# A change to a kernel

A Trainium2 kernel in Tile for eight cores. Each change is traced through the code before it is run; then its result is given, and at the end why.

## The inputs

From the reference program:

~~~python
kernel_name = 'mk_macaron_d1_jaxref_r8_08ded8'
~~~

The reference program's inputs, by name, type and shape, before any split over the cores:

~~~text
L0_attn_x: bfloat16 [8, 512, 256]
L0_attn_w_q: bfloat16 [256, 2048]
L0_attn_w_kv: bfloat16 [256, 1024]
L0_attn_w_dense: bfloat16 [2048, 256]
L0_ffn_sim_matrix: bfloat16 [256, 16]
L0_ffn_gates: bfloat16 [16]
L0_ffn_q_proj: bfloat16 [16, 256, 128]
L0_ffn_k_proj: bfloat16 [16, 256, 128]
L0_ffn_v_proj: bfloat16 [16, 256, 128]
L0_ffn_o_proj: bfloat16 [16, 128, 256]
~~~

## The kernel

This version passes the check below.

~~~python
from concourse import mybir, bass
from concourse.libnrt import PhysicalAddress, get_dma_mask_from_physical, logical_to_physical_core_id
F32 = mybir.dt.float32
BF = mybir.dt.bfloat16
FP16 = mybir.dt.float16
FR = mybir.dt.float32r
A = mybir.ActivationFunctionType
OP = mybir.AluOpType
AX = mybir.AxisListType
P = 128
T = 4
C = 256
E = 16
H = 128
S = 512
GROUPS = 4
HPG = 4
HEADS = 16
EPS = 1e-5
SCALE = 128.0 ** -0.5
NEG = -1.0e30
NX = 6
POOL_E = ((1, 2, 4, 6, 8, 10, 13, 15), (1, 3, 5, 7, 9, 12, 14), (1, 3, 5, 7, 10, 12), (1, 3, 5, 7, 10, 12))
LN2 = 0.6931471805599453
def input_shard_spec():
    return {"L0_attn_x": (("core_a", "core_b", "hbm"), None, None)}
def kernel(tc, ins, outs):
    nc = tc.nc
    x_in = ins["L0_attn_x"]
    out = outs[0]
    with tc.sbuf_pool(name="const", bufs=1) as cp, tc.sbuf_pool(name="work", bufs=1) as wp, tc.sbuf_pool(name="rot", bufs=2) as rp, tc.psum_pool(name="ps", bufs=1) as pp, tc.tile_pool(name="dr", bufs=1, space=bass.MemoryType.DRAM) as dp:
        TAGS = {"U": 2, "B": 2, "C": 2, "D": 2}
        def ps(shape=(P, 512), dt=F32, name="ps", tag="C"):
            return pp.tile(list(shape), dt, name=name, tag=tag, bufs=TAGS[tag])
        x0 = cp.tile([P, T, C], BF, name="x0")
        nc.sync.dma_start(out=x0[:], in_=x_in[0].rearrange("(t p) c -> p t c", p=P))
        sim = cp.tile([P, 2, E], BF, name="sim")
        nc.scalar.dma_start(out=sim[:], in_=ins["L0_ffn_sim_matrix"][:, :].rearrange("(p t) e -> p t e", t=2))
        gat = cp.tile([P, E], BF, name="gat")
        nc.scalar.dma_start(out=gat[:], in_=ins["L0_ffn_gates"][:].partition_broadcast(P))
        W = cp.tile([P, 3, E, 2, H], BF, name="W", tag="sh")
        for c4 in range(4):
            for j, n in enumerate("qkv"):
                src = ins[f"L0_ffn_{n}_proj"][c4 * 4:(c4 + 1) * 4].rearrange("e (p t) h -> p e t h", t=2)
                nc.sync.dma_start(out=W[:, j, c4 * 4:(c4 + 1) * 4], in_=src)
        O = cp.tile([P, E, C], BF, name="O")
        nc.sync.dma_start(out=O[:], in_=ins["L0_ffn_o_proj"][:, :, :].rearrange("e h c -> h e c"))
        Wq = cp.tile([P, 2, HEADS * H], BF, name="Wq")
        nc.sync.dma_start(out=Wq[:], in_=ins["L0_attn_w_q"][:, :].rearrange("(p t) e -> p t e", t=2))
        Wkv = cp.tile([P, 2, 2 * GROUPS * H], BF, name="Wkv")
        nc.sync.dma_start(out=Wkv[:], in_=ins["L0_attn_w_kv"][:, :].rearrange("(p t) e -> p t e", t=2))
        Wd = cp.tile([P, HEADS, C], BF, name="Wd")
        nc.sync.dma_start(out=Wd[:], in_=ins["L0_attn_w_dense"][:, :].rearrange("(h d) c -> d h c", d=P))
        nc.scalar.preload_act_table_set("natural_log_exp_and_others")
        idf = cp.tile([P, P], F32, name="idf")
        nc.gpsimd.memset(idf[:], 0.0)
        nc.gpsimd.affine_select(idf[:], idf[:], pattern=[[1, P]], compare_op=OP.not_equal, fill=1.0, base=0, channel_multiplier=-1)
        idb = cp.tile([P, P], BF, name="idb")
        nc.gpsimd.tensor_copy(idb[:], idf[:])
        idh = cp.tile([P, P], FP16, name="idh")
        nc.gpsimd.tensor_copy(idh[:], idf[:])
        maskn = cp.tile([P, P], BF, name="maskn")
        nc.gpsimd.memset(maskn[:], 0.0)
        nc.gpsimd.affine_select(maskn[:], maskn[:], pattern=[[-1, P]], compare_op=OP.is_ge, fill=NEG, base=0, channel_multiplier=1)
        ones = cp.tile([P, P], F32, name="ones")
        nc.gpsimd.memset(ones[:], 1.0)
        oneb = cp.tile([P, 1], BF, name="oneb")
        nc.gpsimd.memset(oneb[:], 1.0)
        b10 = cp.tile([P, 1], F32, name="b10")
        nc.gpsimd.memset(b10[:], 10.0 * LN2)
        epsb = cp.tile([P, 1], F32, name="epsb")
        nc.gpsimd.memset(epsb[:], EPS)
        sel = cp.tile([E, 6, P], FP16, name="sel")
        nc.gpsimd.memset(sel[:], 0.0)
        nc.gpsimd.affine_select(sel[:], sel[:], pattern=[[-1, 6], [0, P]], compare_op=OP.not_equal, fill=1.0, base=0, channel_multiplier=1)
        def bc_t(ap, n):
            return ap.unsqueeze(1).to_broadcast([P, n, E])
        def bc_e(ap, n):
            return ap.unsqueeze(2).to_broadcast([P, n, E])
        def ln_moments(src, nm, tiles):
            n = len(tiles)
            mv = wp.tile([P, n, 2], F32, name=f"mv_{nm}")
            for k, i in enumerate(tiles):
                st = rp.tile([P, 6], F32, name=f"st_{nm}", tag="bnst", bufs=4)
                nc.vector.bn_stats(st[:], src[:, i, :])
                nc.vector.bn_aggr(mv[:, k, :], st[:])
            return mv
        def ln_scales(mv, nm, n):
            vv = wp.tile([P, 2, n], F32, name=f"vv_{nm}")
            nc.vector.tensor_scalar(vv[:, 0, :], mv[:, :, 1], EPS, None, OP.add)
            rv = wp.tile([P, n], F32, name=f"rv_{nm}")
            nc.vector.reciprocal(rv[:], vv[:, 0, :])
            nc.vector.scalar_tensor_tensor(rv[:], mv[:, :, 1], float(C), rv[:], OP.mult, OP.mult)
            nc.vector.tensor_scalar(vv[:, 1, :], rv[:], 1e-24, float(2.0 ** 50), OP.max, OP.mult)
            ee = wp.tile([P, 2, n], F32, name=f"ee_{nm}")
            nc.scalar.activation(ee[:], vv[:], A.Ln)
            nc.scalar.activation(ee[:], ee[:], A.Exp, scale=-0.5)
            return ee
        def route_steps(raw, mv, ee, nm, first, n):
            r2 = wp.tile([P, n, E], F32, name=f"r2_{nm}")
            if first:
                for i in range(n):
                    nc.vector.scalar_tensor_tensor(r2[:, i, :], simst[:, 1, :], mv[:, i, 0:1], raw[:, i, :], OP.mult, OP.subtract)
                nc.vector.tensor_tensor(r2[:], r2[:], bc_t(isim[:], n), OP.mult)
            else:
                nc.vector.scalar_tensor_tensor(r2[:], raw, -1.0, bc_t(isim[:], n), OP.mult, OP.mult)
            if nm == "a0":
                finish_sig()
            f = wp.tile([P, n], F32, name=f"f_{nm}")
            if first:
                nc.vector.scalar_tensor_tensor(f[:], ee[:, 1, :], -float(2.0 ** 25), ee[:, 0, :], OP.mult, OP.mult)
            else:
                nc.vector.tensor_scalar(f[:], ee[:, 1, :], -float(2.0 ** 25), None, OP.mult)
            L = wp.tile([P, n, E], F32, name=f"L_{nm}")
            for i in range(n):
                nc.vector.scalar_tensor_tensor(L[:, i, :], r2[:, i, :], f[:, i:i + 1], sig[:], OP.mult, OP.subtract)
            top = wp.tile([P, n, 8], F32, name=f"top_{nm}")
            for i in range(n):
                nc.vector.max(top[:, i, :], L[:, i, :])
            mp = wp.tile([P, n], F32, name=f"mp_{nm}")
            nc.vector.tensor_scalar(mp[:], top[:, :, 0], 0.0, None, OP.max)
            G = wp.tile([P, n, E], F32, name=f"G_{nm}")
            nc.vector.scalar_tensor_tensor(G[:], L[:], 0.0, bc_e(mp[:], n), OP.max, OP.subtract)
            w = wp.tile([P, n, E], F32, name=f"w_{nm}")
            nc.scalar.activation(w[:], G[:], A.Exp)
            yield
            ina = wp.tile([P, n], F32, name=f"ina_{nm}")
            nc.vector.tensor_scalar(ina[:], top[:, :, 0], 0.0, None, OP.is_le)
            fb = wp.tile([P, n, E], F32, name=f"fb_{nm}")
            nc.vector.memset(top[:, :, 2:8], 3.0e38)
            for i in range(n):
                nc.vector.match_replace(fb[:, i, :], in_to_replace=top[:, i, :], in_values=L[:, i, :], imm_value=1.0e38)
            nc.vector.scalar_tensor_tensor(fb[:], fb[:], 1.0e38, bc_e(ina[:], n), OP.is_equal, OP.mult)
            nc.vector.scalar_tensor_tensor(w[:], L[:], 0.0, w[:], OP.is_gt, OP.mult)
            nc.vector.tensor_tensor(w[:], w[:], fb[:], OP.max)
            rs = wp.tile([P, n], F32, name=f"rs_{nm}")
            nc.vector.tensor_reduce(rs[:], w[:], axis=AX.X, op=OP.add)
            nc.vector.reciprocal(rs[:], rs[:])
            yield w, rs
        x0T = wp.tile([P, 2, S], BF, name="x0T")
        raw1 = [None, None]
        def x0_turn(p, tag):
            pt = ps((P, 2, 2, P), BF, name="x0T_ps", tag=tag)
            for u in range(2):
                for t in range(2):
                    nc.tensor.transpose(pt[:, t, u, :], x0[:, 2 * p + u, t::2], idb[:])
            return pt
        def x0_copy(p, pt):
            nc.scalar.copy(x0T[:, :, p * 256:(p + 1) * 256], pt[:].rearrange("p t u k -> p t (u k)"))
        def x0_raw(p, tag):
            raw1[p] = r = ps((P, 2, E), F32, name="raw1", tag=tag)
            for u in range(2):
                i = 2 * p + u
                for t in range(2):
                    nc.tensor.matmul(r[:, u, :], lhsT=x0T[:, t, i * P:(i + 1) * P], rhs=sim[:, t, :], start=(t == 0), stop=(t == 1))
        ET = mybir.EngineType
        ms = tc.manual_schedule(engines={ET.PE, ET.Activation, ET.DVE})
        ms.__enter__()
        simf = cp.tile([P, 2, 2, E], F32, name="simf")
        nc.vector.tensor_tensor(simf[:, :, 0, :], sim[:], sim[:], OP.mult)
        nc.vector.tensor_copy(simf[:, :, 1, :], sim[:])
        pt0 = x0_turn(0, "C")
        cs_ps = ps(name="cs_ps", tag="D")
        for t in range(2):
            nc.tensor.matmul(cs_ps[:, 0:2 * E], lhsT=ones[:], rhs=simf[:, t].rearrange("p a e -> p (a e)"), start=(t == 0), stop=(t == 1))
        x0_copy(0, pt0)
        x0_raw(0, "C")
        pt1 = x0_turn(1, "D")
        mv0 = ln_moments(x0, "a0", (0, 1))
        simst = cp.tile([P, 2, E], F32, name="simst")
        nc.vector.tensor_scalar(simst[:, 0, :], cs_ps[:, 0:E], 1e-24, None, OP.max)
        nc.vector.tensor_copy(simst[:, 1, :], cs_ps[:, E:2 * E])
        isim = cp.tile([P, E], F32, name="isim")
        nc.scalar.activation(isim[:], simst[:, 0, :], A.Ln, scale=float(2.0 ** 20))
        nc.scalar.activation(isim[:], isim[:], A.Exp, scale=-0.5, bias=b10[:])
        sig = cp.tile([P, E], F32, name="sig")
        def scales0():
            ee = ln_scales(mv0, "a0", 2)
            nc.vector.tensor_scalar(sig[:], gat[:], -1.0, 80.0, OP.mult, OP.min)
            nc.scalar.activation(sig[:], sig[:], A.Exp)
            nc.scalar.copy(x0T[:, :, 256:512], pt1[:].rearrange("p t u k -> p t (u k)"))
            return ee
        def finish_sig():
            nc.vector.tensor_scalar(sig[:], sig[:], 1.0, None, OP.add)
            nc.vector.reciprocal(sig[:], sig[:])
        st1 = [(mv0, scales0()), None]
        wr1 = wp.tile([P, T, E], F32, name="wr1")
        wm1 = wp.tile([P, T, E], F32, name="wm1")
        wn1 = wp.tile([P, T, E], F32, name="wn1")
        def route1(p):
            mv, ee = st1[p]
            steps = route_steps(raw1[p][:], mv, ee, f"a{p}", True, 2)
            next(steps)
            yield
            w1, rs = next(steps)
            sl = slice(2 * p, 2 * p + 2)
            for u in range(2):
                nc.vector.tensor_scalar(wr1[:, 2 * p + u], w1[:, u], rs[:, u:u + 1], ee[:, 0, u:u + 1], OP.mult, OP.mult)
            yield
            nc.vector.scalar_tensor_tensor(wm1[:, sl], wr1[:, sl], -1.0, bc_e(mv[:, :, 0], 2), OP.mult, OP.mult)
            nc.vector.tensor_tensor(wn1[:, sl], w1[:], bc_e(rs[:], 2), OP.mult)
        ra = route1(0)
        next(ra)
        next(ra)
        csw_ps = ps(name="csw_ps")
        def csw_in(e4):
            for e in range(4 * e4, 4 * e4 + 4):
                for j in range(3):
                    for t in range(2):
                        nc.tensor.matmul(csw_ps[:, j * E + e:j * E + e + 1], lhsT=W[:, j, e, t, :], rhs=oneb[:], start=(t == 0), stop=(t == 1))
        f1 = wp.tile([P, 3072], F32, name="f1")
        acc = f1[:, 0:1536].rearrange("p (t c) -> p t c", t=T)
        accP = f1[:, 1536:3072].rearrange("p (t c) -> p t c", t=T)
        pool_first = [True] * T
        def qkv_unit(i, e, first):
            pt = ps((P, 3, H), F32, name="P_ps", tag="UBD"[e % 3] if i < 2 else "UB"[e % 2])
            for t in range(2):
                nc.tensor.matmul(pt[:], lhsT=x0T[:, t, i * P:(i + 1) * P], rhs=W[:, :, e, t, :], start=(t == 0), stop=(t == 1))
            pf = pt[:].rearrange("p j h -> p (j h)")
            ws = wr1[:, i, e:e + 1]
            if e in POOL_E[i]:
                if pool_first[i]:
                    nc.scalar.activation(accP[:, i, :], pf, A.Copy, scale=ws)
                    pool_first[i] = False
                else:
                    tmp = rp.tile([P, 3 * H], F32, name="tmpP", tag="tmpP", bufs=4)
                    nc.scalar.activation(tmp[:], pf, A.Copy, scale=ws)
                    nc.gpsimd.tensor_tensor(accP[:, i, :], accP[:, i, :], tmp[:], OP.add)
            elif first:
                nc.scalar.activation(acc[:, i, :], pf, A.Copy, scale=ws)
            else:
                nc.vector.scalar_tensor_tensor(acc[:, i, :], pf, ws, acc[:, i, :], OP.mult, OP.add)
        qT1 = wp.tile([P, S], F32, name="qT1")
        kT1 = wp.tile([P, S], F32, name="kT1")
        def mean_corr(i):
            cp_ = ps((P, 3 * H), F32, name="corr_ps", tag="CD"[i] if i < 2 else "U")
            nc.tensor.matmul(cp_[:], lhsT=wmT[:, i * P:(i + 1) * P], rhs=cswT[:], start=True, stop=True)
            return cp_
        def mean_first(p):
            for i in (2 * p, 2 * p + 1):
                nc.scalar.copy(accP[:, i, :], mean_corr(i)[:])
                pool_first[i] = False
        def qkv_finish(i):
            nc.vector.tensor_tensor(acc[:, i, :], accP[:, i, :], acc[:, i, :], OP.add)
            if i < 2:
                nc.vector.tensor_tensor(acc[:, i, :], mean_corr(i)[:], acc[:, i, :], OP.add)
            tp = ps((P, 2, P), F32, name="qkT_ps", tag="CD"[i] if i < 2 else "U")
            for j in range(2):
                nc.tensor.transpose(tp[:, j, :], acc[:, i, j * H:(j + 1) * H], idf[:])
            nc.scalar.copy(qT1[:, i * P:(i + 1) * P], tp[:, 0, :])
            nc.scalar.copy(kT1[:, i * P:(i + 1) * P], tp[:, 1, :])
        def softmax_rows(sc, L, pdst, nm, norm=True):
            mx = rp.tile([P, 1], F32, name=f"smx_{nm}", tag="smx", bufs=8)
            nc.vector.tensor_reduce(mx[:], sc[:, 0:L], axis=AX.X, op=OP.max)
            nc.vector.tensor_scalar(mx[:], mx[:], -SCALE, None, OP.mult)
            sm = rp.tile([P, 1], F32, name=f"ssm_{nm}", tag="ssm", bufs=8)
            nc.scalar.activation(pdst, sc[:, 0:L], A.Exp, bias=mx[:], scale=SCALE, accum_out=sm[:])
            nc.vector.reciprocal(sm[:], sm[:])
            if norm:
                nc.vector.tensor_scalar(pdst, pdst, sm[:], None, OP.mult)
            return sm
        aoT1 = wp.tile([P, S], FP16, name="aoT1")
        V1 = wp.tile([P, T, H], FP16, name="V1")
        rs1 = wp.tile([P, T], F32, name="rs1")
        def ffn1_attn(i):
            L = (i + 1) * P
            tag = "CD"[i] if i < 2 else "U"
            nc.vector.tensor_copy(V1[:, i, :], acc[:, i, 2 * H:3 * H])
            sc = ps(name="sc1", tag=tag)
            if i:
                nc.tensor.matmul(sc[:, 0:i * P], lhsT=qT1[:, i * P:(i + 1) * P], rhs=kT1[:, 0:i * P], start=True, stop=True)
            nc.tensor.matmul(sc[:, i * P:L], lhsT=qT1[:, i * P:(i + 1) * P], rhs=kT1[:, i * P:L], start=True, stop=False)
            nc.tensor.matmul(sc[:, i * P:L], lhsT=idb[:], rhs=maskn[:], start=False, stop=True)
            pr = rp.tile([P, S], FP16, name="pr1", tag="pr1", bufs=2)
            rs = softmax_rows(sc, L, pr[:, 0:L], "f1", norm=False)
            nc.vector.tensor_scalar(rs1[:, i:i + 1], rs[:], 0.5, None, OP.mult)
            yield
            ptp = ps((P, T, P), FP16, name="PT1_ps", tag=tag)
            for j in range(i + 1):
                nc.tensor.transpose(ptp[:, j, :], pr[:, j * P:(j + 1) * P], idh[:])
            pts = rp.tile([P, T, P], FP16, name="PT1", tag="PT1", bufs=2)
            nc.scalar.copy(pts[:, 0:i + 1, :], ptp[:, 0:i + 1, :])
            yield
            ao = ps((P, P), F32, name="ao1", tag=tag)
            for j in range(i + 1):
                nc.tensor.matmul(ao[:], lhsT=V1[:, j, :], rhs=pts[:, j, :], start=(j == 0), stop=(j == i))
            nc.scalar.copy(aoT1[:, i * P:(i + 1) * P], ao[:])
        x1 = wp.tile([P, T, C], F32, name="x1")
        wT = wp.tile([E, 4, 256], FP16, name="wT")
        wdr = [dp.tile([E, 256], FP16, name=f"wdr{k}") for k in range(4)]
        def spread(k, wsrc, tag, e0, eng):
            if k not in spreads:
                spreads[k] = wp.tile([P, E, 256], FP16, name=f"wbc{k}", tag=f"wbc{k % 2}")
            bc = spreads[k]
            wT_ps = ps((E, 256), F32, name="wT_ps", tag=tag)
            for u in range(2):
                nc.tensor.transpose(wT_ps[:, u * P:(u + 1) * P], wsrc[:, u, :], idf[:])
            (nc.vector.tensor_copy if k >= 2 else nc.scalar.copy)(wT[:, k, :], wT_ps[:])
            eng.dma_start(out=wdr[k][e0:E], in_=wT[e0:E, k, :])
            for ea, eb in ((e0, 6), (6, E)):
                if ea < eb:
                    eng.dma_start(out=bc[:, ea:eb], in_=wdr[k][ea:eb].partition_broadcast(P))
            for e in range(0, e0, 2):
                bp = ps((P, 2, 256), F32, name="wbc_ps", tag=tag)
                for u in range(2):
                    nc.tensor.matmul(bp[:, u, :], lhsT=sel[:, e + u, :], rhs=wT[:, k, :], start=True, stop=True)
                nc.scalar.copy(bc[:, e:e + 2, :], bp[:])
            return bc
        spreads = {}
        wbc1 = [None, None]
        def ffn1_o(i):
            op_ = ps((P, C), F32, name="o1_ps", tag="C" if i < 2 else "U")
            for q4 in range(4):
                wa = rp.tile([P, 4, P], FP16, name="wa1", tag="wa3", bufs=4)
                nc.vector.tensor_tensor(wa[:], aoT1[:, i * P:(i + 1) * P].unsqueeze(1).to_broadcast([P, 4, P]), wbc1[i // 2][:, 4 * q4:4 * q4 + 4, i % 2 * P:(i % 2 + 1) * P], OP.mult)
                for k in range(4):
                    e = 4 * q4 + k
                    nc.tensor.matmul(op_[:], lhsT=wa[:, k, :], rhs=O[:, e, :], start=(e == 0), stop=(e == E - 1))
                if q4 < 3:
                    yield
            nc.vector.scalar_tensor_tensor(x1[:, i, :], op_[:], rs1[:, i:i + 1], x0[:, i, :], OP.mult, OP.add)
            yield
        def g_qkv(p):
            for e in range(E):
                for i in (2 * p, 2 * p + 1):
                    qkv_unit(i, e, e == 0)
                    yield
        def g_chain(p):
            for i in (2 * p, 2 * p + 1):
                qkv_finish(i)
                yield
            if p == 0:
                for i in range(2):
                    for _ in ffn1_attn(i):
                        pass
                    yield
                return
            pair = [ffn1_attn(i) for i in (2, 3)]
            for _ in range(3):
                for a in pair:
                    next(a, None)
                yield
        def g_o(p):
            for i in (2 * p, 2 * p + 1):
                yield from ffn1_o(i)
        def run(*gens, drain=True):
            lists = [(g, n) for g, n in gens]
            total = max(n for _, n in lists)
            done = [0] * len(lists)
            for k in range(total):
                for q, (g, n) in enumerate(lists):
                    while done[q] * total < (k + 1) * n:
                        done[q] += 1
                        next(g, None)
            for g, _ in lists if drain else ():
                for _ in g:
                    pass
        def seq(*gens):
            for g in gens:
                yield from g
        wmT = wp.tile([E, S], FR, name="wmT")
        def wm_in(p):
            wmT_ps = ps((E, 2, P), F32, name="wmT_ps")
            for u in range(2):
                nc.tensor.transpose(wmT_ps[:, u, :], wm1[:, 2 * p + u, :], idf[:])
            nc.scalar.copy(wmT[:, p * 256:(p + 1) * 256], wmT_ps[:].rearrange("p u k -> p (u k)"))
        q0 = g_qkv(0)
        def units(n):
            for _ in range(n):
                next(q0)
        units(6)
        csw_in(0)
        x0_raw(1, "C")
        ms.__exit__(None, None, None)
        tc.no_sync_barrier()
        with tc.manual_schedule(engines={ET.PE}):
            units(2)
            mv1 = ln_moments(x0, "a1", (2, 3))
            st1[1] = (mv1, ln_scales(mv1, "a1", 2))
            units(4)
            rb = route1(1)
            next(rb)
            csw_in(1)
            units(2)
            next(rb)
            units(6)
            for r in (ra, rb):
                next(r, None)
            csw_in(2)
            units(2)
            wm_in(0)
            units(10)
            csw_in(3)
        csw = wp.tile([P, 3 * E], F32, name="csw")
        nc.scalar.copy(csw[:], csw_ps[:, 0:3 * E])
        cswT_ps = ps((E, 3 * H), F32, name="cswT_ps")
        for j in range(3):
            nc.tensor.transpose(cswT_ps[:, j * H:(j + 1) * H], csw[:, j * E:(j + 1) * E], idf[:])
        cswT = wp.tile([E, 3 * H], FR, name="cswT")
        nc.scalar.copy(cswT[:], cswT_ps[:])
        for p in range(2):
            wbc1[p] = spread(p, wn1[:, 2 * p:2 * p + 2], "C", 0, nc.sync)
        c0 = g_chain(0)
        next(c0)
        next(c0)
        wm_in(1)
        mean_first(1)
        q1 = g_qkv(1)
        run((c0, 2), (q1, 6), drain=False)
        run((q1, 12), (g_o(0), 8), drain=False)
        run((q1, 4), drain=False)
        xnT = wp.tile([P, 2, S], FP16, name="xnT")
        kT = wp.tile([P, GROUPS, S], FP16, name="kT")
        V = wp.tile([P, T, GROUPS, H + 1], FP16, name="V")
        nc.gpsimd.memset(V[:, :, :, H:H + 1], 1.0)
        ctxT = wp.tile([P, 2, HEADS, 256], FP16, name="ctxT")
        x2 = wp.tile([P, T, C], F32, name="x2")
        rsall = wp.tile([P, T, HEADS], F32, name="rsall")
        def attn_in(p, tag):
            tl = (2 * p, 2 * p + 1)
            mv2 = wp.tile([P, 2, 2], F32, name=f"mv_b{p}")
            rstd = wp.tile([P, 2], F32, name=f"rstd_b{p}")
            for u, i in enumerate(tl):
                st = rp.tile([P, 6], F32, name=f"st_b{p}", tag="bnst", bufs=4)
                nc.vector.bn_stats(st[:], x1[:, i, :])
                nc.vector.bn_aggr(mv2[:, u, :], st[:])
            nc.scalar.activation(rstd[:], mv2[:, :, 1], A.Ln, bias=epsb[:])
            nc.scalar.activation(rstd[:], rstd[:], A.Exp, scale=-0.5)
            pt = ps((P, 2, 2, P), FP16, name="xnT_ps", tag=tag)
            for u, i in enumerate(tl):
                xn = rp.tile([P, C], FP16, name="xn2", tag="xn2", bufs=2)
                nc.vector.tensor_scalar(xn[:], x1[:, i, :], mv2[:, u, 0:1], rstd[:, u:u + 1], OP.subtract, OP.mult)
                for t in range(2):
                    nc.tensor.transpose(pt[:, t, u, :], xn[:, t::2], idh[:])
            sl = slice(p * 256, (p + 1) * 256)
            nc.scalar.copy(xnT[:, :, sl], pt[:].rearrange("p t u k -> p t (u k)"))
            for g2 in range(GROUPS // 2):
                pt = ps((P, 2, 256), F32, name="k_ps", tag=tag)
                for u in range(2):
                    g = 2 * g2 + u
                    for t in range(2):
                        nc.tensor.matmul(pt[:, u, :], lhsT=Wkv[:, t, g * H:(g + 1) * H], rhs=xnT[:, t, sl], start=(t == 0), stop=(t == 1))
                nc.scalar.copy(kT[:, 2 * g2:2 * g2 + 2, sl], pt[:])
                yield
            for i in tl:
                pt = ps((P, GROUPS, H), F32, name="v_ps", tag=tag)
                for t in range(2):
                    nc.tensor.matmul(pt[:], lhsT=xnT[:, t, i * P:(i + 1) * P], rhs=Wkv[:, t, GROUPS * H:2 * GROUPS * H], start=(t == 0), stop=(t == 1))
                nc.vector.tensor_copy(V[:, i, :, 0:H], pt[:])
        class Heads:
            def __init__(self, p, h0):
                self.p, self.h0, self.g = p, h0, h0 // HPG
                self.sl = slice(p * 256, (p + 1) * 256)
            def q(self):
                qp = ps((P, 2, 256), F32, name="q_ps", tag="D")
                for u in range(2):
                    h = self.h0 + u
                    for t in range(2):
                        nc.tensor.matmul(qp[:, u, :], lhsT=Wq[:, t, h * H:(h + 1) * H], rhs=xnT[:, t, self.sl], start=(t == 0), stop=(t == 1))
                self.qh = rp.tile([P, 2, 256], FP16, name="qh", tag="qh", bufs=3)
                (nc.vector.tensor_copy if self.p else nc.scalar.copy)(self.qh[:], qp[:])
            def scores(self):
                nj = 2 * self.p + 2
                self.PT = PT = rp.tile([P, 4, 2, 256], FP16, name="PT", tag="PT", bufs=3)
                for j in range(nj):
                    sc = ps((P, 2, 256), F32, name="sc", tag="BBDB"[j] if self.p else "B")
                    q0 = 0 if j < nj - 1 else P
                    for u in range(2):
                        nc.tensor.matmul(sc[:, u, q0:], lhsT=kT[:, self.g, j * P:(j + 1) * P], rhs=self.qh[:, u, q0:], start=True, stop=True)
                    nc.scalar.activation(PT[:, j, :, q0:], sc[:, :, q0:], A.Exp, scale=SCALE)
                    if j >= nj - 2:
                        nc.gpsimd.affine_select(PT[:, j, :, q0:q0 + P], PT[:, j, :, q0:q0 + P], pattern=[[0, 2], [1, P]], compare_op=OP.is_ge, fill=0.0, base=0, channel_multiplier=-1)
            def av(self):
                h0 = self.h0
                self.ctx = rp.tile([P, 2, 2, H], FP16, name="ctx", tag="ctx", bufs=4)
                for u2 in range(2):
                    i = 2 * self.p + u2
                    av = ps((P, 2, H + 1), F32, name="av_ps", tag="C")
                    for u in range(2):
                        for j in range(i + 1):
                            nc.tensor.matmul(av[:, u, :], lhsT=self.PT[:, j, u, u2 * P:(u2 + 1) * P], rhs=V[:, j, self.g, :], start=(j == 0), stop=(j == i))
                    rs = rsall[:, i, h0:h0 + 2]
                    nc.vector.reciprocal(rs, av[:, :, H])
                    nc.vector.tensor_tensor(self.ctx[:, :, u2, :], av[:, :, 0:H], rs.unsqueeze(2).to_broadcast([P, 2, H]), OP.mult)
            def out(self):
                if self.p == 0 or self.h0 < HEADS - 4:
                    nc.sync.dma_start_transpose(out=ctxT[:, self.p, self.h0:self.h0 + 2, :].rearrange("d u (a k) -> d (u a) k", a=2), in_=self.ctx[:].rearrange("k u a d -> k (u a d)"))
                    return
                tp = ps((P, 2, 2, P), FP16, name="ctxT_ps", tag="D")
                for u2 in range(2):
                    for u in range(2):
                        nc.tensor.transpose(tp[:, u, u2, :], self.ctx[:, u, u2, :], idh[:])
                dst = ctxT[:, self.p, self.h0:self.h0 + 2, :]
                src = tp[:].rearrange("p u a k -> p u (a k)")
                nc.vector.tensor_copy(dst, src)
        def g_heads(p):
            hs = [Heads(p, h0) for h0 in range(0, HEADS, 2)]
            n = len(hs)
            for k in range(n + 3):
                if k < n:
                    hs[k].q()
                if 0 <= k - 1 < n:
                    hs[k - 1].scores()
                if 0 <= k - 2 < n:
                    hs[k - 2].av()
                if 0 <= k - 3 < n:
                    hs[k - 3].out()
                yield
        def dense_mm(i, tag="U", heads=range(HEADS), pt=None):
            if pt is None:
                pt = ps((P, C), F32, name="d_ps", tag=tag)
            for h in heads:
                nc.tensor.matmul(pt[:], lhsT=ctxT[:, i // 2, h, i % 2 * P:(i % 2 + 1) * P], rhs=Wd[:, h, :], start=(h == 0), stop=(h == HEADS - 1))
            return pt
        def dense_add(i, pt):
            nc.vector.tensor_tensor(x2[:, i, :], pt[:], x1[:, i, :], OP.add)
        def dense(i):
            dense_add(i, dense_mm(i))
        xhT = wp.tile([P, 2, S], FP16, name="xhT")
        xlT = wp.tile([P, 2, S], FP16, name="xlT")
        wbc = [None, None]
        def ffn2_route(p):
            tl = (2 * p, 2 * p + 1)
            mv3 = ln_moments(x2, f"c{p}", tl)
            ee3 = ln_scales(mv3, f"c{p}", 2)
            raw3 = ps((P, 2, E), F32, name="raw3", tag="U")
            pts = [ps((P, 2, 2, P), FP16, name="xhT_ps", tag="U"), ps((P, 2, 2, P), FP16, name="xlT_ps", tag="U")]
            sl = slice(p * 256, (p + 1) * 256)
            for u, i in enumerate(tl):
                xf = rp.tile([P, C], F32, name="xf3", tag="xf3", bufs=2)
                nc.vector.tensor_scalar(xf[:], x2[:, i, :], mv3[:, u, 0:1], ee3[:, 0, u:u + 1], OP.subtract, OP.mult)
                xh = rp.tile([P, C], FP16, name="xh3", tag="xh3", bufs=2)
                nc.scalar.copy(xh[:], xf[:])
                xl = rp.tile([P, C], FP16, name="xl3", tag="xl3", bufs=2)
                nc.vector.tensor_tensor(xl[:], xf[:], xh[:], OP.subtract)
                for t in range(2):
                    nc.tensor.transpose(pts[0][:, t, u, :], xh[:, t::2], idh[:])
                    nc.tensor.transpose(pts[1][:, t, u, :], xl[:, t::2], idh[:])
            nc.scalar.copy(xhT[:, :, sl], pts[0][:].rearrange("p t u k -> p t (u k)"))
            nc.vector.tensor_copy(xlT[:, :, sl], pts[1][:].rearrange("p t u k -> p t (u k)"))
            for u, i in enumerate(tl):
                n = 0
                for src in (xhT, xlT):
                    for t in range(2):
                        nc.tensor.matmul(raw3[:, u, :], lhsT=src[:, t, i * P:(i + 1) * P], rhs=sim[:, t, :], start=(n == 0), stop=(n == 3))
                        n += 1
            w3, rs3 = list(route_steps(raw3[:], mv3, ee3, f"c{p}", False, 2))[-1]
            nc.vector.tensor_tensor(w3[:], w3[:], bc_e(rs3[:], 2), OP.mult)
            wbc[p] = spread(2 + p, w3, "U", 6 if p else 0, nc.scalar)
        qT3 = wp.tile([P, S], FR, name="qT3")
        kT3 = wp.tile([P, S], FR, name="kT3")
        V3 = wp.tile([P, T, H], FP16, name="V3")
        def x_tile(p, e):
            X = rp.tile([P, 2, 256], FP16, name="X3", tag="X3", bufs=NX)
            x_fill(X, p, e)
            return X
        def x_fill(X, p, e):
            nc.vector.tensor_tensor(X[:], xhT[:, :, p * 256:(p + 1) * 256], wbc[p][:, e, :].unsqueeze(1).to_broadcast([P, 2, 256]), OP.mult)
        def ffn2_qkv(p, pre=(), late=0):
            rest = []
            def v_mm(e, X):
                for t in range(2):
                    for u in range(2):
                        nc.tensor.matmul(vp[:, u, :], lhsT=X[:, t, u * P:(u + 1) * P], rhs=W[:, 2, e, t, :], start=e == 0 and t == 0 and u == 0, stop=e == E - 1 and t == 1, skip_group_check=True)
            sl = slice(p * 256, (p + 1) * 256)
            qk = ps((P, 2, 256), F32, name="qk3_ps", tag="D" if p == 0 else "B")
            vp = ps((P, 2, H), F32, name="v3_ps", tag="D" if p == 0 else "B")
            for e in range(E):
                X = pre[e] if e < len(pre) else x_tile(p, e)
                for t in range(2):
                    st, sp = (e == 0 and t == 0), (e == E - 1 and t == 1)
                    for j in range(2):
                        nc.tensor.matmul(qk[:, j, :], lhsT=W[:, j, e, t, :], rhs=X[:, t, :], start=st and j == 0, stop=sp, skip_group_check=True)
                if e < E - late:
                    v_mm(e, X)
                else:
                    rest.append((e, X))
                yield
            nc.scalar.copy(qT3[:, sl], qk[:, 0, :])
            nc.vector.tensor_copy(kT3[:, sl], qk[:, 1, :])
            if late:
                yield
            for e, X in rest:
                v_mm(e, X)
            nc.scalar.copy(V3[:, 2 * p:2 * p + 2, :], vp[:])
            yield
        xo = wp.tile([P, T, C], BF, name="xo")
        def ffn2_out(i):
            p, u = i // 2, i % 2
            L = (i + 1) * P
            sc = ps(name="sc3")
            if i:
                nc.tensor.matmul(sc[:, 0:i * P], lhsT=qT3[:, i * P:(i + 1) * P], rhs=kT3[:, 0:i * P], start=True, stop=True)
            nc.tensor.matmul(sc[:, i * P:L], lhsT=qT3[:, i * P:(i + 1) * P], rhs=kT3[:, i * P:L], start=True, stop=False)
            nc.tensor.matmul(sc[:, i * P:L], lhsT=idb[:], rhs=maskn[:], start=False, stop=True)
            pr = rp.tile([P, S], FP16, name="pr3", tag="pr3", bufs=2)
            rs = softmax_rows(sc, L, pr[:, 0:L], "f3", norm=False)
            nc.vector.tensor_scalar(rs[:], rs[:], 0.5, None, OP.mult)
            yield
            ptp = ps((P, T, P), FP16, name="PT3_ps")
            for j in range(i + 1):
                nc.tensor.transpose(ptp[:, j, :], pr[:, j * P:(j + 1) * P], idh[:])
            pts = rp.tile([P, T, P], FP16, name="PT3", tag="PT3", bufs=2)
            nc.scalar.copy(pts[:, 0:i + 1, :], ptp[:, 0:i + 1, :])
            yield
            ao = ps((P, P), F32, name="ao3")
            for j in range(i + 1):
                nc.tensor.matmul(ao[:], lhsT=V3[:, j, :], rhs=pts[:, j, :], start=(j == 0), stop=(j == i))
            aoT = rp.tile([P, P], FP16, name="aoT3", tag="aoT3", bufs=2)
            nc.scalar.copy(aoT[:], ao[:])
            yield
            op_ = ps((P, C), F32, name="o3_ps", tag="U")
            for q4 in range(4):
                wa = rp.tile([P, 4, P], FP16, name="wa3", tag="wa3", bufs=4)
                nc.vector.tensor_tensor(wa[:], aoT[:].unsqueeze(1).to_broadcast([P, 4, P]), wbc[p][:, 4 * q4:4 * q4 + 4, u * P:(u + 1) * P], OP.mult)
                for k in range(4):
                    e = 4 * q4 + k
                    nc.tensor.matmul(op_[:], lhsT=wa[:, k, :], rhs=O[:, e, :], start=(e == 0), stop=(e == E - 1))
                if q4 == 1:
                    yield
            nc.vector.scalar_tensor_tensor(xo[:, i, :], op_[:], rs[:], x2[:, i, :], OP.mult, OP.add)
        def exact_attention():
            def head(g, hh):
                pt = ps(name="qx_ps")
                for t in range(2):
                    nc.tensor.matmul(pt[:], lhsT=Wq[:, t, bass.ds(g * (HPG * H) + hh * H, H)], rhs=xnT[:, t, :], start=(t == 0), stop=(t == 1))
                qh = rp.tile([P, 2, 256], FP16, name="qhx", tag="qh", bufs=3)
                qv = qh[:].rearrange("p a b -> p (a b)")
                nc.scalar.copy(qv, pt[:])
                for i in range(T):
                    L = (i + 1) * P
                    sc = ps(name="scx")
                    if i:
                        nc.tensor.matmul(sc[:, 0:i * P], lhsT=qv[:, i * P:(i + 1) * P], rhs=kT[:, bass.ds(g, 1), 0:i * P], start=True, stop=True)
                    nc.tensor.matmul(sc[:, i * P:L], lhsT=qv[:, i * P:(i + 1) * P], rhs=kT[:, bass.ds(g, 1), i * P:L], start=True, stop=False)
                    nc.tensor.matmul(sc[:, i * P:L], lhsT=idb[:], rhs=maskn[:], start=False, stop=True)
                    pr = rp.tile([P, S], FP16, name="prx", tag="pr3", bufs=2)
                    softmax_rows(sc, L, pr[:, 0:L], "x")
                    tp = ps((P, T, P), FP16, name="PTx_ps")
                    for j in range(i + 1):
                        nc.tensor.transpose(tp[:, j, :], pr[:, j * P:(j + 1) * P], idh[:])
                    pts = rp.tile([P, T, P], FP16, name="PTx", tag="PT3", bufs=2)
                    nc.scalar.copy(pts[:, 0:i + 1, :], tp[:, 0:i + 1, :])
                    ct = ps((P, P), F32, name="ctx_psx")
                    for j in range(i + 1):
                        nc.tensor.matmul(ct[:], lhsT=V[:, j, bass.ds(g, 1), 0:H], rhs=pts[:, j, :], start=(j == 0), stop=(j == i))
                    nc.vector.tensor_copy(ctxT[:, i // 2, bass.ds(g * HPG + hh, 1), i % 2 * P:(i % 2 + 1) * P], ct[:].unsqueeze(1))
            with tc.For_i(0, GROUPS) as g:
                with tc.For_i(0, HPG) as hh:
                    head(g, hh)
            with tc.For_i(0, 2) as p:
                with tc.For_i(0, 2) as u:
                    pt = ps((P, C), F32, name="dx_ps")
                    for h in range(HEADS):
                        nc.tensor.matmul(pt[:], lhsT=ctxT[:, bass.ds(p, 1), h, bass.ds(u * P, P)], rhs=Wd[:, h, :], start=(h == 0), stop=(h == HEADS - 1))
                    nc.vector.tensor_tensor(x2[:, bass.ds(2 * p + u, 1), :], pt[:].unsqueeze(1), x1[:, bass.ds(2 * p + u, 1), :], OP.add)
            ffn2_route(0)
            for e, X in enumerate(pre):
                x_fill(X, 0, e)
        a1 = wp.tile([P, T * HEADS], F32, name="rng1")
        a2 = wp.tile([P, 1], F32, name="rng2")
        fi = wp.tile([1, 1], mybir.dt.int32, name="rng")
        def range_rows():
            rv = rsall[:].rearrange("p t h -> p (t h)")
            nc.vector.tensor_scalar(a1[:], rv, 0.0, None, OP.is_gt)
            nc.vector.scalar_tensor_tensor(a1[:], rv, 256.0, a1[:], OP.is_le, OP.mult)
            nc.vector.tensor_reduce(a2[:], a1[:], axis=AX.X, op=OP.min)
        def range_count():
            fp = ps((1, 1), F32, name="rng_ps")
            nc.tensor.matmul(fp[:], lhsT=a2[:], rhs=ones[:, 0:1], start=True, stop=True)
            nc.vector.tensor_copy(fi[:], fp[:])
        def range_load():
            return nc.values_load(fi[0:1, 0:1], min_val=0, max_val=P)
        a0 = attn_in(0, "C")
        next(a0)
        run((q1, 10))
        c1 = g_chain(1)
        next(c1)
        next(c1)
        next(c1)
        next(c1)
        run((a0, 2))
        next(c1)
        g0 = g_heads(0)
        next(g0)
        run((g_o(1), 8), (g0, 3), drain=False)
        run((attn_in(1, "U"), 1))
        run((g0, 6))
        g1 = g_heads(1)
        next(g1)
        next(g1)
        dense(0)
        dense(1)
        ffn2_route(0)
        for _ in range(8):
            next(g1)
        with tc.block(), tc.manual_schedule(engines={ET.PE, ET.DVE}):
            early = range(HEADS - 2)
            d2 = dense_mm(2, "B", early)
            d3 = dense_mm(3, "B", early)
            range_rows()
            pre = [x_tile(0, e) for e in range(NX)]
            run((g1, 1))
            range_count()
            late = range(HEADS - 2, HEADS)
            dense_mm(2, "B", late, d2)
            dense_mm(3, "B", late, d3)
            good = range_load()
        with tc.If(good < P, preferred_fallthrough_block=True):
            exact_attention()
        dense_add(2, d2)
        dense_add(3, d3)
        q3 = ffn2_qkv(0, pre)
        for _ in range(NX):
            next(q3)
        ffn2_route(1)
        run((q3, 16 - NX))
        outs_ = [ffn2_out(i) for i in range(T)]
        def step(*tiles):
            for i in tiles:
                next(outs_[i], None)
                yield
        q3 = ffn2_qkv(1, late=4)
        first = step(0, 1, 0, 1, 0, 1)
        for k in range(E):
            next(q3)
            if k in (1, 3, 6, 8, 11, 13):
                next(first)
        next(q3)
        run((step(2, 3), 2))
        next(q3)
        run((step(0, 0, 2, 1, 3, 2, 1, 3, 2, 2, 3, 3), 12))
        every = cp.tile([P, T, 7, C], BF, name="every", tag="sh")
        with tc.collective(replica_groups=[list(range(8))], shared_outs=[every[:]], sems=T) as cc:
            recv = cc.sems
            for arm in tc.SwitchCoreId([ET.Pool, ET.SP], n=128):
                r = arm.logical % 8
                root = arm.logical - r
                if r == 0:
                    cc.wait_entry_barrier(synchronizes=[every[:]])
                    masks = [get_dma_mask_from_physical(logical_to_physical_core_id(root + k), logical_to_physical_core_id(root)) for k in range(1, 8)]
                    total = sum(bin(m).count("1") for m in masks)
                    for i in range(T):
                        nc.sync.dma_start(out=out[0, i * P:(i + 1) * P, :], in_=xo[:, i, :])
                        cc.wait_inc(recv[i], total, acquire=[every[:, i]])
                        nc.sync.dma_start(out=out[1:8, i * P:(i + 1) * P, :].rearrange("b p c -> p b c"), in_=every[:, i])
                else:
                    src = logical_to_physical_core_id(arm.logical)
                    dst = logical_to_physical_core_id(root)
                    pa = PhysicalAddress.from_phys(dst, node_id=arm.node_id_4)
                    for i in range(T):
                        cc.remote_dma(every[:, i, r - 1, :], xo[:, i, :], remote_sem=recv[i], pid=pa.pnc, routing_id=pa.rid, dma_engine_mask=get_dma_mask_from_physical(src, dst))
~~~

## The check

Each version is built for the chip and then run in the instruction-level simulator with its race detector on. The run must end, and the outputs must be finite and agree with the reference within bounds. A version can fail by a data race, a semaphore race, a deadlock, NaN or inf, wrong values, a read of memory that it has not written, or a refusal by the build. The simulator fills memory that was never written with NaN and refuses most reads of bytes that still belong to an earlier tile. Tile gives a tile its slot at its first write; tiles of one tag take their slots in the order in which the code first writes them, while other ready work may be reordered; a deadlock over slots is found when the kernel is built.

## Change 1, to the kernel above

~~~diff
--- before.py
+++ after.py
@@ -692,19 +692,25 @@
         dense(0)
         dense(1)
         ffn2_route(0)
-        for _ in range(8):
+        for _ in range(5):
             next(g1)
+        d2 = dense_mm(2, "U", range(4))
+        next(g1)
+        d3 = dense_mm(3, "U", range(4))
+        next(g1)
+        dense_mm(2, "U", range(4, 8), d2)
+        next(g1)
+        dense_mm(3, "U", range(4, 8), d3)
         with tc.block(), tc.manual_schedule(engines={ET.PE, ET.DVE}):
-            early = range(HEADS - 2)
-            d2 = dense_mm(2, "B", early)
-            d3 = dense_mm(3, "B", early)
+            dense_mm(2, "U", range(8, HEADS - 2), d2)
             range_rows()
-            pre = [x_tile(0, e) for e in range(NX)]
             run((g1, 1))
             range_count()
+            dense_mm(3, "U", range(8, HEADS - 2), d3)
+            pre = [x_tile(0, e) for e in range(NX)]
             late = range(HEADS - 2, HEADS)
-            dense_mm(2, "B", late, d2)
-            dense_mm(3, "B", late, d3)
+            dense_mm(2, "U", late, d2)
+            dense_mm(3, "U", late, d3)
             good = range_load()
         with tc.If(good < P, preferred_fallthrough_block=True):
             exact_attention()
~~~

### Trace

1. The hunk, in its order.
 - `for _ in range(5): next(g1)` replaces eight trips. The other three are spread between four new calls.
 - `d2 = dense_mm(2, "U", range(4))` and `d3 = dense_mm(3, "U", range(4))` allocate from PSUM tag `U` instead of `B`. They are extended with heads 4 to 7 outside the block.
 - In the block, heads 8 to 13 of `d2` come before `range_rows()`. Heads 8 to 13 of `d3` come after `range_count()`.
 - `pre` moves from after `range_rows()` to after `d3`'s middle heads. It uses tag `X3`, six slots.
 - The late calls pass `"U"`, but `pt` is given, so that argument is unused.
 - Unchanged below: `tc.If(...)` with `exact_attention()`, then `dense_add(2, d2)` and `dense_add(3, d3)`.

2. Are the heads of `ctxT` present when `dense_mm` reads them? `g_heads(1)` has n = 8 and runs k = 0..10. Two trips come before `dense(0)`, then five, so k = 0..6 are done. `hs[k - 3].out()` has run for indices 0..3, which is heads 0..7. `dense_mm(2, "U", range(4))` reads `ctxT[:, 1, 0:4]`: written. The next trips are k = 7, 8 and 9, giving `out` for h0 = 8, 10 and 12. Heads 4..7 were written by k = 6. In the block, `range(8, HEADS - 2)` is heads 8..13, whose last writer is `out` of h0 = 12 at k = 9. The late heads 14 and 15 come from `run((g1, 1))`, k = 10. Every read follows its write in code order, and Tile makes the wait for the DMA transposes. This closes.

3. Are the accumulation flags whole? `start=(h == 0)` occurs once per tile, in `range(4)`, and `stop=(h == HEADS - 1)` once, in `late`. `d2` and `d3` are two tiles of `U`. A `(P, C)` fp32 tile has 1024 bytes per partition and is padded to one bank, so they lie in different banks. The Trainium skill's PSUM page says that a `first_mm` matmul clears written bits only in its own bank and quadrants, so `d3`'s start leaves `d2`'s partial sum alone. The other matmuls in between (`q`, `scores`, `av`, `out`, `range_count`) use tags D, B and C, which are other banks. This closes.

4. Does the new order in the block make a cycle? PE is manual: `d2` 8..13, the transposes of `out` for h0 = 14, the `rng_ps` matmul, `d3` 8..13, then late `d2` and `d3`. DVE is manual: `range_rows`, the `tensor_copy` of `out`, the copy to `fi`, then six `x_fill` multiplies. The `rng_ps` matmul needs `a2`, the third instruction of `range_rows`. `range_rows` reads `rsall`, whose last columns were written by `hs[7].av()` at k = 9, before the block. The late matmuls need the `tensor_copy` of `out`, which precedes `fi`'s copy on DVE. Nothing on PE waits for `pre`. No cycle here.

5. Does `pre` still have its data and slots? `x_fill` reads `xhT[:, :, 0:256]` and `wbc[0]`, both written by `ffn2_route(0)` earlier. `X3` has `bufs=NX` = 6, and six tiles are taken. `pre` is still defined before `exact_attention()` is called. This closes.

6. Can `d2` and `d3` obtain their `U` slots? `TAGS["U"]` is 2. `ffn2_route(0)` first writes its `U` tiles in the order `xhT_ps`, `xlT_ps`, `raw3`, then `wT_ps` from `spread(2, w3, "U", 0, nc.scalar)`. With e0 = 0 the loop `range(0, e0, 2)` is empty, so there is no `wbc_ps`. All four have their last readers within that call: the copies to `xhT` and `xlT`, the `scalar_tensor_tensor` on `raw`, and the copy to `wT`. `d2` takes the slot freed by `raw3` and `d3` the one freed by `wT_ps`. `Heads` never asks for `U`. The two first writes succeed.

7. How long are both slots held? The last accessors are `nc.vector.tensor_tensor(x2[:, i, :], pt[:], x1[:, i, :], OP.add)` in `dense_add(2, d2)` and `dense_add(3, d3)`. Both stand after the `with tc.If(...)` body. So from the second `dense_mm` through the end of the If, both `U` slots are occupied.

8. Does anything between need a `U` slot? The block holds only `rng_ps` (C) and the tile of `out` (D). The If body is `exact_attention()`. `qx_ps`, `scx`, `PTx_ps`, `ctx_psx` and `dx_ps` use the default tag `C`. Near its end it calls `ffn2_route(0)`, which asks for:
 - `raw3 = ps((P, 2, E), F32, name="raw3", tag="U")`
 - `pts = [ps(..., name="xhT_ps", tag="U"), ps(..., name="xlT_ps", tag="U")]`
 - `wT_ps` through `spread(..., "U", ...)`.
The first write is the transpose into `pts[0]`. It needs a slot of `U`, and both belong to `d2` and `d3`.

9. Could `dense_add` run before the If and free a slot? A Tile `If` is scheduled as one unit, and outside instructions do not interleave with it. Also, `exact_attention` writes `x2[:, bass.ds(2 * p + u, 1), :]`, covering tiles 2 and 3, and `dense_add` writes `x2[:, 2, :]` and `x2[:, 3, :]` afterwards in code order. The write-after-write dependence holds `dense_add` behind the If. So the `xhT_ps` transpose waits for a release that depends on an instruction behind itself.

10. Does it matter that the branch is normally not taken? The body of the If is traced and its slots assigned whatever `good` holds at run time, so the cycle exists when the kernel is built. With `d2` and `d3` on `B` the conflict was absent: nothing in `exact_attention` names `B`.

11. Remaining places: `ffn2_qkv(0, pre)` uses D and comes after both `dense_add` calls. `ffn2_route(1)` uses `U` after them too. `qk3_ps` and `v3_ps` of p = 1 use B, now free earlier. No further fault.

12. Weighing: head order, flags, `X3` and engine order in the block hold. The one fault is certain on every schedule. `d2` and `d3` hold both slots of `U` across the If, while `ffn2_route(0)` inside it needs `U` tiles. The forecast is a deadlock over slots, found at the build before any run.

Verdict before the run: it deadlocks (chance of passing: 4 in 100).

### Result

The version deadlocked.

~~~text
concourse.bass_interp.DeadlockException: Deadlock detected!
Tile every_2792 (needed by I-2794, InstRemoteDMABroadcastHostgenTriggerAnt from kernel.py::740) is waiting for a slot of tag 'sh' of pool 'const' (bufs=1); all of that tag's slots are held by W_114.
Tile xhT_ps_2106 (needed by I-1930, BassTileConditionalBlock from kernel.py::715) is waiting for a slot of tag 'U' of pool 'ps' (bufs=2); all of that tag's slots are held by d_ps_1738, d_ps_1791.
If the tiles on a line above must be live at the same time, raise bufs= for their tag or give some of them another tag.
Core 0, ins I-2180, InstTensorTensor from kernel.py::516 deadlocked waiting for instruction I-2088, InstTensorTensor from kernel.py::656 to complete in instruction I-2180
Core 0, ins I-2181, InstTensorTensor from kernel.py::516 deadlocked waiting for instruction I-2088, InstTensorTensor from kernel.py::656 to complete in instruction I-2181
Core 0, ins I-2184, InstMatmult from kernel.py::573 deadlocked waiting for instruction I-2174, InstTensorTensor from kernel.py::558 to complete in instruction I-2184
Core 0, ins I-2185, InstMatmult from kernel.py::573 deadlocked waiting for instruction I-2174, InstTensorTensor from kernel.py::558 to complete in instruction I-2185
Core 0, ins I-2185, InstMatmult from kernel.py::573 deadlocked waiting for instruction I-2184, InstMatmult from kernel.py::573 to start in instruction I-2185
Core 0, ins I-2186, InstMatmult from kernel.py::573 deadlocked waiting for instruction I-2185, InstMatmult from kernel.py::573 to start in instruction I-2186
Core 0, ins I-2187, InstMatmult from kernel.py::573 deadlocked waiting
~~~

## Trying a fix

Steps 7 to 9 found this: xhT_ps_2106, needed by conditional block I-1930, lacks a U slot because d_ps_1738 and d_ps_1791 hold both. The every_2792 line likely follows from it. The fallback's ffn2_route(0) needs a free tag; B is idle there. The message is cut.

~~~diff
--- before.py
+++ after.py
@@ -520,10 +520,10 @@
         xlT = wp.tile([P, 2, S], FP16, name="xlT")
         wbc = [None, None]
-        def ffn2_route(p):
+        def ffn2_route(p, tag="U"):
             tl = (2 * p, 2 * p + 1)
             mv3 = ln_moments(x2, f"c{p}", tl)
             ee3 = ln_scales(mv3, f"c{p}", 2)
-            raw3 = ps((P, 2, E), F32, name="raw3", tag="U")
-            pts = [ps((P, 2, 2, P), FP16, name="xhT_ps", tag="U"), ps((P, 2, 2, P), FP16, name="xlT_ps", tag="U")]
+            raw3 = ps((P, 2, E), F32, name="raw3", tag=tag)
+            pts = [ps((P, 2, 2, P), FP16, name="xhT_ps", tag=tag), ps((P, 2, 2, P), FP16, name="xlT_ps", tag=tag)]
             sl = slice(p * 256, (p + 1) * 256)
             for u, i in enumerate(tl):
@@ -547,5 +547,5 @@
             w3, rs3 = list(route_steps(raw3[:], mv3, ee3, f"c{p}", False, 2))[-1]
             nc.vector.tensor_tensor(w3[:], w3[:], bc_e(rs3[:], 2), OP.mult)
-            wbc[p] = spread(2 + p, w3, "U", 6 if p else 0, nc.scalar)
+            wbc[p] = spread(2 + p, w3, tag, 6 if p else 0, nc.scalar)
         qT3 = wp.tile([P, S], FR, name="qT3")
         kT3 = wp.tile([P, S], FR, name="kT3")
@@ -655,5 +655,5 @@
                         nc.tensor.matmul(pt[:], lhsT=ctxT[:, bass.ds(p, 1), h, bass.ds(u * P, P)], rhs=Wd[:, h, :], start=(h == 0), stop=(h == HEADS - 1))
                     nc.vector.tensor_tensor(x2[:, bass.ds(2 * p + u, 1), :], pt[:].unsqueeze(1), x1[:, bass.ds(2 * p + u, 1), :], OP.add)
-            ffn2_route(0)
+            ffn2_route(0, "B")
             for e, X in enumerate(pre):
                 x_fill(X, 0, e)
~~~

The last B tiles before the If are the sc tiles of hs[7].scores() at k = 8, and their readers precede the block. The fallback route therefore finds both B slots, and raw3 and wT_ps reuse them. PSUM stays at eight banks, and qk3_ps and v3_ps of p = 1 come later. d2 and d3 keep U until dense_add. The remaining risk is a hidden ordering fault around the open groups, judged small. Chance of passing: 89 in 100.

The patched version passed the check.

The run confirms that the patched version builds and agrees with the reference; it was not run on a chip. The patch cures the fault: `d2` and `d3` keep their early start on `U`, and the tiles inside the If take `B`. Whether the run entered the fallback is not shown. Another place needs mending: after `exact_attention()` writes tiles 2 and 3 of `x2`, both `dense_add` calls overwrite them, as they already did before the change.

## Why change 1 failed

A tile keeps its slot until its last use, and a Tile If is scheduled as one unit, so a slot held across the If is unavailable to any tile inside it. The rule comes from `TAGS` in the code together with the language's account of slots and If blocks; the run confirms it. Before the change `d2` and `d3` were on `B`, a tag that nothing inside the If used.

On a chip. The build stops while the instructions are being ordered, so no program exists and nothing reaches a chip.

The trace in hindsight. The forecast was right, and steps 6 to 9 decided it. Step 10 inferred that the If body takes slots whichever way the branch goes; the message settles it, since the conditional block itself is named as waiting. The trace did not foresee the `every` line, which is likely downstream: `W` still has readers in `ffn2_qkv`, after the If. The patched version keeps the head order of step 2 and the flags of step 3, and it passed.

To carry over. When a tile stays live across a Tile If, list every tile of its tag requested inside the If body, called helpers included. If tiles whose last use must come after the If already hold all `bufs` slots of a tag and the body requests another tile of that tag, the build deadlocks. Tiles used one after another inside the If may share a slot, as the four on the two slots of `B` do in the patched version.
